# A change to a kernel

A Trainium2 kernel in raw Bass. Each change is traced through the code before it is run; then its result is given, and at the end why.

## The inputs

From the reference program:

~~~python
kernel_name = 'mk_conv_attn_hybrid_d2_conv_nhwc128_r2_5cfb89'
~~~

The reference program's inputs, by name, type and shape:

~~~text
x: float32 [2, 32, 32, 64]
L0_conv_norm1_g: float32 [64]
L0_conv_norm1_b: float32 [64]
L0_conv_qkv_w: float32 [64, 192]
L0_conv_qkv_b: float32 [192]
L0_conv_rpb: float32 [4, 13, 13]
L0_conv_proj_w: float32 [64, 64]
L0_conv_proj_b: float32 [64]
L0_conv_norm2_g: float32 [64]
L0_conv_norm2_b: float32 [64]
L0_conv_fc1_w: float32 [64, 256]
L0_conv_fc1_b: float32 [256]
L0_conv_fc2_w: float32 [256, 64]
L0_conv_fc2_b: float32 [64]
L1_attn_Wq: float32 [64, 512]
L1_attn_Wk: float32 [64, 512]
L1_attn_Wv: float32 [64, 512]
L1_attn_Wu: float32 [512, 64]
L1_attn_bu: float32 [64]
L1_ffn_ffn_w1: float32 [33, 19, 64, 256]
L1_ffn_ffn_b1: float32 [33, 19, 256]
L1_ffn_ffn_w2: float32 [33, 19, 256, 64]
L1_ffn_ffn_b2: float32 [33, 19, 64]
L1_ffn_wq: float32 [33, 19, 64, 64]
L1_ffn_wk: float32 [33, 19, 64, 64]
L1_ffn_wv: float32 [33, 19, 64, 64]
L1_ffn_wo: float32 [33, 19, 64, 64]
L1_ffn_attn_mask: bool [33, 19]
L1_ffn_ffn_mask: bool [33, 19]
~~~

## The kernel

This version passes the check below. Parts that the changes do not touch are left out, as marked.

~~~python
from contextlib import ExitStack
import numpy as np
import concourse.bass as bass
from concourse import mybir
F32 = mybir.dt.float32
F16 = mybir.dt.float16
I32 = mybir.dt.int32
U8 = mybir.dt.uint8
ALU = mybir.AluOpType
ACT = mybir.ActivationFunctionType
AX = mybir.AxisListType
P = 128
B, HH, WW, C = 2, 32, 32, 64
TOK = HH * WW
NT = TOK // P
BLK = 512
NB = TOK // BLK
EPS = 1e-5
NEG = -1e30
NH0, WIN = 4, 7
# ... lines 21 to 24 left out
NTILE = B * NT
UN0 = NTILE * NH0
NH1 = 8
NPAIR = NH1 // 2
QT = BLK // P
NG = B * NPAIR * NB
UNITS = NG * NT
# ... lines 32 to 35 left out
LN = 6
# ... lines 37 to 44 left out
def key_chunks(t):
    first, rows, kind = window_keys(t)
    at, n = first * WW, rows * WW
    out = []
    while n > 0:
# ... lines 50 to 52 left out
        at, n = at + k, n - k
    return out
VTILES = [(WW + P * j, min(P, TOK - WW - P * j)) for j in range(NT)] + [(0, P), (P, 3 * WW)]
LAG_SUM, LAG_DRAIN, LAG_PROJ, LAG_WEIGH = 6, 7, 8, 9
# ... lines 57 to 60 left out
AHEAD, LAG_VAL = 11, 2
Y_PHASE, PIECE_PHASE, SHIFT_PHASE = 2, 4, 6
def build(nc, a, out):
    ctx = ExitStack()
    with ctx:
        def sb(name, shape, dt=F32):
            return ctx.enter_context(nc.sbuf_tensor(name, shape, dt))
        def sem(name):
            return ctx.enter_context(nc.semaphore(name))
        PS = ctx.enter_context(nc.psum_tensor("PS", [P, 8, 512], F32))
# ... lines 71 to 88 left out
        fb1 = sb("fb1", [P, 2])
# ... lines 90 to 95 left out
        mix = sb("mix", [P, NPAIR, 2, C])
        wqk = sb("wqk", [P, 2, NH1, 2, C], F16)
        xall = sb("xall", [P, B * NT, C])
# ... lines 99 to 113 left out
        most = sb("most", [P, 2, QT, 2, 2])
# ... lines 115 to 161 left out
        G0 = [part_of_PT(2, TOK), prob[:, 0:2, :]]
        xT = part_of_PT(B, TOK)[0:C + 1]
        V0 = part_of_PT(B, NT + 2, NH0, 32)
        wT = part_of_PT(3, NPAIR, 2, C)
# ... lines 166 to 176 left out
        consts_made = sem("consts_made")
# ... lines 178 to 187 left out
        def core(name):
            return {k: sem(f"{name}_{k}") for k in
                    ("scored", "biased", "maxed", "exped", "inverted", "scaled", "lo_turned", "hi_turned",
                     "lo_drained", "hi_drained", "out_summed", "out_drained", "y_filled", "y_drained")}
        c0 = core("nat")
        side_filled = sem("side_filled")
        side_drained = {"act": sem("side_drained_by_scalar"), "dve": sem("side_drained_by_vector")}
# ... lines 195 to 198 left out
        biased = sem("nat_residual_biased")
        summed = sem("nat_heads_summed")
        attended = sem("nat_residual_made")
        c1 = {k: sem(f"glob_{k}") for k in
              ("tried", "tried_max", "scored", "exped", "out_summed", "out_drained", "y_filled", "y_drained")}
        most_joined = sem("glob_most_joined")
# ... lines 205 to 210 stand in the diff
        piece_filled = sem("glob_piece_filled")
        piece_high = sem("glob_piece_high_made")
        piece_drained = sem("glob_piece_drained")
        weighed = sem("glob_weighed")
# ... lines 215 to 242 left out
        def plan(img, what, banks, who):
            for n, bank in enumerate(banks):
                SIDE.append(((what, img, n), bank, who[n]))
        for img in range(B):
            plan(img, "x", ((0, 1), (2, 3))[img], ("act", "dve"))
            plan(img, "q", (2, 3), ("dve", "dve"))
            plan(img, "k", ((0, 1), (2, 3))[img], ("dve", "dve"))
            plan(img, "v", (2, 3), ("dve", "dve"))
        plan(0, "wT", (2, 3, 2), ("dve",) * 3)
# ... lines 252 to 259 stand in the diff
        split = [key for key, _, _ in SIDE if key[0] in "qka"]
        def side_bank(key):
            return PS[:, SIDE[order[key]][1], :]
        def side_wait(e, key):
            n = order[key]
            who = SIDE[n][2]
# ... lines 266 to 277 stand in the diff
            nf = e.alloc_register("fed")
            nu = e.alloc_register("updates")
            for r in (na, nf, nu):
                e.reg_mov(r, 0)
# ... lines 282 to 322 left out
                r = start - i + WIN - 1
                part = slice(WW * di, WW * (di + 1))
                emit(di, copy(tabs[kind][part, :, start - first:start - first + WIN, :], toff[:, :, r:r + WIN, :], *args))
        def group(g):
# ... lines 327 to 333 stand in the diff
            return PS[:, 6 + (g + 1) % 2, :]
# ... lines 335 to 342 stand in the diff
            bu, bg = base(n), base(ngroups)
            def score(u):
                g, lane, qt = u // GRP, u % 2, (u % GRP) // 2
# ... lines 346 to 348 left out
                for part in range(2):
                    for j in range(NB):
                        mm = pe.matmul(scores2[u % 2][:, j * BLK:(j + 1) * BLK], qS[:, part, lane, q0:q0 + P],
                                       kS[:, lane, j * BLK:(j + 1) * BLK], start=(part == 0), stop=(part == 1))
                mm.then_inc(s["scored"], 1)
            def turn(u):
                pe.wait_ge(s["scaled"], bu + (u + 1))
                for half, bank, filled, drained in ((0, LO, "lo_turned", "lo_drained"),
# ... lines 357 to 363 left out
                    tr.then_inc(s[filled], 1)
# ... lines 365 to 393 left out
        def _(pe):
            def fill(key, mms):
                n = order[key]
                before = [m for m in range(n) if SIDE[m][1] == SIDE[n][1]]
                if before:
                    side_wait(pe, SIDE[before[-1]][0])
                mms(side_bank(key)).then_inc(side_filled, 1)
            def turn_norm(what, img, k, twice=False, blocks=range(NB)):
                pe.wait_ge(normed, k)
                for blk in blocks:
                    def tr(bank):
                        for j in range(QT):
                            t = blk * QT + j
                            n, src = (P, V[:, img * NT + t, :]) if twice else (C, xn[:, (k - 1) % 2, t, :])
                            m = pe.transpose(bank[0:n, j * P:(j + 1) * P], src, ident[:, :])
                        return m
                    fill((what, img, blk), tr)
            def queries_keys(what, img):
                w = wqk0[:, "qk".index(what)].rearrange("c h l d -> c (h l d)")
                for blk in range(NB):
                    if what == "q":
                        side_wait(pe, ("x", img, blk))
                    fill((what, img, blk), lambda bank: pe.matmul(
                        bank, w, xT[:, img, blk * BLK:(blk + 1) * BLK],
                        start=True, stop=True))
            def value_tiles(img):
                for n, tiles in enumerate((range(NT), range(NT, NT + 2))):
                    def go(bank):
                        for m, j in enumerate(tiles):
                            t0, k = VTILES[j]
                            mm = pe.matmul(bank[0:k, m * C:(m + 1) * C], xT[:, img, t0:t0 + k], wqkv[:, 2, :],
# ... lines 425 to 434 stand in the diff
                def go(bank):
                    for t in tiles:
                        for half in range(2):
                            mm = pe.matmul(bank[:, t * C:(t + 1) * C], G0[img][:, half, t * P:(t + 1) * P],
                                           fc2[:, half, :], start=(half == 0), stop=(half == 1))
# ... lines 440 to 445 stand in the diff
                    go(side_bank(("mlp", img, 0)))
            def turn_weights(n):
                def go(bank):
                    for pair in range(NPAIR):
                        m = pe.transpose(bank[:, pair * P:(pair + 1) * P],
                                         w1[:, n, 2 * pair:2 * pair + 2, :].rearrange("p h c -> p (h c)"), ident[:, :])
                    return m
                fill(("wT", 0, n), go)
            def mix_weights(lane):
                rows = slice(C * lane, C * lane + C)
                for n in range(2):
                    side_wait(pe, ("wT", 0, n))
                def go(bank):
                    for pair in range(NPAIR):
                        m = pe.matmul(bank[:, pair * C:(pair + 1) * C],
                                      wT[rows, 0, pair].rearrange("p a c -> p (a c)"), wT[rows, 1, pair, 0, :],
                                      start=True, stop=True)
                    return m
                fill(("mix", 0, lane), go)
            def fold_values():
                side_wait(pe, ("wT", 0, 2))
                def go(bank):
                    for pair in range(NPAIR):
                        for lane in range(2):
                            rows = slice(C * lane, C * lane + C)
                            m = pe.matmul(bank[rows, pair * C:(pair + 1) * C], wT[rows, 2, pair, 0, :],
                                          wu0[rows, pair, :], start=True, stop=True)
                    return m
                fill(("wu", 0, 0), go)
# ... lines 475 to 496 left out
            def nat_score(u):
                T, h = u // NH0, u % NH0
                img, t = T // NT, T % NT
                first, rows, kind = window_keys(t)
                if u >= 2:
                    pe.wait_ge(c0["biased"], u - 1)
                if u == UN0 // B:
                    side_wait(pe, ("k", 1, 0))
                    side_wait(pe, ("k", 1, 1))
                keep_busy(PS[:, u % 2, :])
                hr = slice(32 * h, 32 * h + 32)
                for part in range(2):
                    mm = pe.matmul(PS[:, u % 2, 0:rows * WW], q0S[hr, img, part, t * P:(t + 1) * P],
                                   k0S[hr, img, first * WW:(first + rows) * WW],
                                   start=(part == 0), stop=(part == 1))
                mm.then_inc(c0["scored"], 1)
            def nat_turn(u):
                pe.wait_ge(c0["exped"], u + 1)
                half = ("lo", "hi")[u % 2]
                bank = (LO, HI)[u % 2]
                if u >= 2:
                    pe.wait_ge(c0[half + "_drained"], u // 2)
                keep_busy(bank)
                for n, (_, k, _) in enumerate(key_chunks(u // NH0 % NT)):
                    tr = pe.transpose(bank[:, n * P:(n + 1) * P], prob[:, u % 3, n * P:(n + 1) * P], ident[:, :])
                tr.then_inc(c0[half + "_turned"], 1)
            def nat_values(T):
                for half in ("lo", "hi"):
                    pe.wait_ge(c0[half + "_drained"], NH0 // 2 * (T + 1))
                if T == NT:
                    side_wait(pe, ("v", 1, 1))
                if T >= 1:
                    pe.wait_ge(c0["out_drained"], T)
                chunks = key_chunks(T % NT)
                for n, (_, k, slot) in enumerate(chunks):
                    for h in range(NH0):
                        mm = pe.matmul(OB[32 * h:32 * h + 32, 0:P], V0[0:k, T // NT, slot, h, :],
                                       PT0[0:k, (T * NH0 + h) % (2 * NH0), n, :],
                                       start=(n == 0), stop=(n == len(chunks) - 1))
                mm.then_inc(c0["out_summed"], 1)
            def nat_project(T):
                if T:
                    pe.wait_ge(c0["y_drained"], T)
                pe.wait_ge(c0["out_drained"], T + 1)
                pe.matmul(YB[:, 0:NH0 * C + NH0], OT0[:, T % 2, :], pw0[:, :], start=True, stop=True)\
                  .then_inc(c0["y_filled"], 1)
            def project(n, bank):
                g, lane = PIECES[n]
                _, pair, blk, _ = group(g)
                for part in range(2):
# ... lines 547 to 600 stand in the diff
                qt, half = u // 2, u % 2
                if a:
                    pe.wait_ge(c1["tried_max"], a)
                if u == 0:
                    pe.wait_ge(piece_drained, 2 * (g + 1))
                q0 = toks.start + qt * P
                k0 = img * TOK + half * BLK
                for lane, keys in enumerate((aS, aH)):
                    rows = slice(C * lane, C * lane + C)
                    mm = pe.matmul(PS[:, 2 + lane, :], qS[rows, 0, lane, q0:q0 + P], keys[rows, k0:k0 + BLK],
                                   start=True, stop=True)
                mm.then_inc(c1["tried"], 1)
            def scores(t):
                g, kt = divmod(t, NT)
                img, _, _, toks = group(g)
                if kt == 0:
# ... lines 617 to 624 stand in the diff
                        mm = pe.matmul(PS[:, score_banks(t) + lane, :], aS[:, k0:k0 + P], qS[:, part, lane, toks],
                                       start=(part == 0), stop=(part == 1))
                mm.then_inc(c1["scored"], 1)
            def glob_values(v):
                g, kt = divmod(v, NT)
                img = group(g)[0]
# ... lines 631 to 640 stand in the diff
                    if g == (ROW_T + 3) // NT:
                        pe.wait_ge(control_ready, 1)
                    if g >= 2:
                        pe.wait_ge(c1["y_drained"], 2 * (g - 1))
                for lane in range(2):
                    cols = slice(C * lane, C * lane + C)
                    mm = pe.matmul(PS[cols, 6 + g % 2, :], V[:, img * NT + kt, cols], PT[:, g % 2, lane, kt, :],
                                   start=(kt == 0), stop=(kt == NT - 1))
                if kt == NT - 1:
                    mm.then_inc(c1["out_summed"], 1)
            def head_outputs(g, half):
                pair = group(g)[1]
                if half == 0:
                    pe.wait_ge(c1["out_drained"], g + 1)
                else:
                    pe.wait_ge(c1["y_drained"], 2 * g + 1)
# ... lines 657 to 661 left out
                mm.then_inc(c1["y_filled"], 1)
            def turn_shift(g):
                pe.wait_ge(shift_made, g + 1)
                pe.wait_ge(piece_drained, min(2 * (g + 3), 2 * NG))
                if g >= 2:
                    pe.wait_ge(c1["y_drained"], 2 * (g - 1))
# ... lines 668 to 673 left out
            def turn_state(blk, bank):
                which = ("lo", "hi")[blk % 2]
                for j in range(QT):
                    m = pe.transpose(bank[0:C, j * P:(j + 1) * P], xn[:, blk // NB, (blk % NB) * QT + j, :], ident[:, :])
# ... lines 678 to 683 stand in the diff
                    scores(t)
                if 0 <= t + AHEAD < UNITS:
                    try_scores(t + AHEAD)
                if 0 <= t - LAG_VAL < UNITS:
                    glob_values(t - LAG_VAL)
# ... lines 689 to 720 stand in the diff
                if t == STATE_T:
                    pe.wait_ge(normed, 3 * B + 1)
                    pe.wait_ge(shift_drained, 2 * (STATE_T // NT + 2))
                    turn_state(0, small_bank(STATE_T // NT))
# ... lines 725 to 727 left out
                if t == ROW_T:
                    pe.wait_ge(shift_drained, 2 * (ROW_T // NT + 2))
# ... lines 730 to 814 left out
        def act_attention(act, s, base, ngroups):
            n = GRP * ngroups
            bu, bg = base(n), base(ngroups)
            for i in range(n + LAG_YD):
                if i < n:
# ... lines 820 to 822 left out
                    act.activation(prob[:, i % 3, :], scores2[i % 2], ACT.Exp, bias=negm[:, i % 4:i % 4 + 1],
                                   scale=1.0, accum_out=rsum[:, i % 4:i % 4 + 1]).then_inc(s["exped"], 1)
# ... lines 825 to 835 left out
        def _(act):
# ... lines 837 to 851 left out
            def drain(key, out, func, **kw):
                act.wait_ge(side_filled, order[key] + 1)
                n = out.shape[0]
                ins = act.activation(out, side_bank(key)[0:n, :], func, **kw)
                ins.then_inc(*((side_high, 1) if key in split else (side_drained["act"], 1)))
            def drain_x(img, what, col):
                dst = xT[0:C, img, :] if what == "x" else yT[img]
                drain((what, img, 0), dst[:, 0:BLK], ACT.Identity, scale=norm[:, col:col + 1],
                      bias=norm[:, col + 1:col + 2])
# ... lines 861 to 866 left out
            def drain_h(img, blk):
                for half in range(2):
                    drain(("h", img, 2 * blk + half), G0[img][:, half, blk * BLK:(blk + 1) * BLK], ACT.Gelu,
                          bias=fb1[:, half:half + 1], scale=1.0)
            def drain_a(img, blocks=range(NB)):
                for blk in blocks:
                    key = ("a", img, blk)
# ... lines 874 to 891 left out
            def high_part(piece, bank, scales=(None, 1.0 / C), made=piece_high):
                what, lane, blk = piece
                if what == "v":
                    half = QT // 2
                    ins = act.activation(V[:, blk * QT:blk * QT + half, :],
                                         bank[:, 0:half * P].rearrange("p (t c) -> p t c", t=half), ACT.Copy)
                else:
                    dst = kS[:, lane] if what == "k" else qS[:, 0, lane]
                    ins = act.activation(dst[:, blk * BLK:(blk + 1) * BLK], bank, ACT.Copy,
                                         scale=scales["kq".index(what)])
                ins.then_inc(made, 1)
            def high_query(n, bank):
                g, lane = PIECES[n]
                act.wait_ge(piece_filled, n + 1)
                act.activation(qS[:, 0, lane, group(g)[3]], bank, ACT.Copy, scale=1.0 / C).then_inc(piece_high, 1)
# ... lines 907 to 912 left out
            for i in range(UN0 + LAG_DRAIN - NH0 + 1):
                if i < UN0:
# ... lines 915 to 919 left out
                    act.activation(prob[:, i % 3, 0:w], sbias[:, i % 3, 0:w], ACT.Exp,
                                   bias=negm[:, i % 4:i % 4 + 1], scale=-1.0).then_inc(c0["exped"], 1)
                u = i - 2
                if 0 <= u < UN0 and u % 2 == 0:
                    act.wait_ge(c0["lo_turned"], u // 2 + 1)
                    nat_drain(act.activation, ACT.Copy, LO, u).then_inc(c0["lo_drained"], 1)
                if i >= LAG_DRAIN and (i - LAG_DRAIN) % NH0 == 0:
                    T = (i - LAG_DRAIN) // NH0
                    act.wait_ge(c0["out_summed"], T + 1)
                    act.activation(OT0[:, T % 2, :], OB[:, 0:P], ACT.Copy).then_inc(c0["out_drained"], 1)
                if i == at_step["x", 1][1]:
                    drain_x(1, "x", 0)
# ... lines 932 to 939 left out
                if i == at_step["wu", 0][1]:
                    drain_values()
                if i == at_step["y", 0][1]:
                    drain_x(0, "y", 2)
                if i == at_step["h", 0][1]:
                    drain_h(0, 0)
                if i == at_step["H", 0][1]:
# ... lines 947 to 955 stand in the diff
            for t in STEPS:
                g, phase = divmod(t, NT)
                if 0 <= t < UNITS:
                    act.wait_ge(c1["scored"], t + 1)
                    b0 = score_banks(t)
                    act.activation(PT[:, g % 2, :, phase, :], PS[:, b0:b0 + 2, :], ACT.Exp).then_inc(c1["exped"], 1)
                if 1 <= g <= NG and phase == 1:
                    act.wait_ge(c1["out_summed"], g)
# ... lines 964 to 984 stand in the diff
                    drain_a(1, (1,))
                if t == STATE_T:
                    drain_state(0, small_bank(STATE_T // NT))
# ... lines 988 to 995 left out
            def attend(na, step, slot):
# ... lines 997 to 999 left out
                twice = ws[:, :, :].rearrange("c n (o d) -> c n o d", o=1).to_broadcast([C, 3, 2, C])
                for rows in (slice(0, C), slice(C, P)):
                    act.activation(wsS[rows, 0], twice, ACT.Copy).then_inc(routed_high, 1)
# ... lines 1003 to 1006 left out
                act.wait_ge(c2["y_drained"], base(N2["y"]) + N2["y"])
            def feed(nf, step, slot):
# ... lines 1009 to 1019 left out
                for two, bank in enumerate((LO, HI)):
                    act.wait_ge(ffn_out_filled, act.snap(nf * 2) + (two + 1))
                    act.activation(aT[:, 2 * two * BLK:(2 * two + 1) * BLK], bank[0:C, :], ACT.Identity,
                                   bias=b2s[0:C, 0:1], scale=1.0).then_inc(rf["lo_drained"], 1)
            scan(act, attend, feed, None)
        @block.gpsimd
        def _(pool):
# ... lines 1027 to 1079 left out
            def split_weights():
                side_wait(pool, ("mix", 0, 1))
                twice = mix[:, :, :, :].rearrange("p n l (o c) -> p (n l) o c", o=1).to_broadcast([P, NH1, 2, C])
# ... lines 1083 to 1131 left out
        def _(dve):
# ... lines 1133 to 1136 left out
            def moment(k, x, n):
# ... lines 1138 to 1153 left out
            def moments(k, x):
                for n in range(LN):
                    moment(k, x, n)
# ... lines 1157 to 1167 left out
            def filled(key):
                dve.wait_ge(side_filled, order[key] + 1)
                return side_bank(key)
            def tiles_of(img):
                return slice(img * NT, (img + 1) * NT)
            def drain_x(img, what, col):
                bank = filled((what, img, 1))
                dst = xT[0:C, img, :] if what == "x" else yT[img]
                dve.tensor_scalar(dst[:, BLK:TOK], bank[0:C, :], norm[:, col:col + 1], norm[:, col + 1:col + 2],
                                  ALU.mult, ALU.add).then_inc(side_drained["dve"], 1)
# ... lines 1178 to 1199 left out
            def low_part(piece, bank, scales=(None, 1.0 / C), done=piece_drained):
                what, lane, blk = piece
                toks = slice(blk * BLK, (blk + 1) * BLK)
                if what == "v":
                    half = QT // 2
# ... lines 1205 to 1213 left out
            def weigh_heads(T):
# ... lines 1215 to 1219 left out
                dve.tensor_tensor(yh[:, T % YH], YB[:, 0:NH0 * C].rearrange("p (h c) -> p h c", h=NH0),
                                  rinv0[:, T % 2, :].rearrange("p (h o) -> p h o", o=1).to_broadcast([P, NH0, C]),
                                  ALU.mult).then_inc(c0["y_drained"], 1)
            def add_mlp(img):
# ... lines 1224 to 1226 left out
                dve.tensor_tensor(x1, xb[:, tiles_of(img), :], bank.rearrange("p (t c) -> p t c", t=NT), ALU.add)\
                   .then_inc(side_drained["dve"], 1)
                side_wait(dve, ("mlp", img, 0))
                dve.tensor_tensor(x2[:, tiles_of(img), :], x1, rows(bu1[:, :]), ALU.add).then_inc(biased, 1)
            def drain_a(img, blocks=range(NB)):
                for blk in blocks:
                    toks = slice(img * TOK + blk * BLK, img * TOK + (blk + 1) * BLK)
                    dve.tensor_tensor(aS[C:P, toks], split_bank(("a", img, blk))[C:P, :], aH[C:P, toks], ALU.subtract)\
                       .then_inc(side_drained["dve"], 1)
            def centre_weights(n):
                bank = filled(("wT", 0, n)).rearrange("p (m c) -> p m c", c=C)
                dve.tensor_copy(wT0[:, n, :], bank[:, :, 0]).then_inc(weights_first, 1)
                dve.wait_ge(weights_first, n + 1)
                dve.tensor_tensor(wT[:, n].rearrange("p n a c -> p (n a) c"), bank, bc(wT0[:, n, :], 2 * NPAIR), ALU.subtract)\
                   .then_inc(side_drained["dve"], 1)
            def low_query(n, bank):
                g, lane = PIECES[n]
                toks = group(g)[3]
# ... lines 1245 to 1250 stand in the diff
            dve.wait_ge(bias_expanded, 1)
            dve.wait_ge(consts_made, 2)
            n = NH0 * REL
            for bank in range(4):
                j0, k = 9 * bank, min(9, WW - 9 * bank)
                last = dve.tensor_tensor(tall[:, :, j0:j0 + k].rearrange("p n j -> p j n"),
                                         PS[0:WW, 4 + bank, 0:k * n].rearrange("p (j n) -> p j n", n=n),
# ... lines 1258 to 1261 left out
            drain_x(0, "x", 0)
# ... lines 1263 to 1266 left out
            dve.tensor_reduce(low_rows[:, :], second, AX.XY, ALU.add, negate=True).then_inc(low_rows_made, 1)
# ... lines 1268 to 1270 left out
            dve.wait_ge(consts_made, 3)
# ... lines 1272 to 1276 left out
            for i in range(UN0 + LAG_WEIGH - NH0 + 1):
                if i == (NT - 1) * NH0:
                    dve.wait_ge(last_table_made, ROWS)
                if i < UN0:
                    _, nrows, kind = window_keys(i // NH0 % NT)
# ... lines 1282 to 1285 left out
                    dve.tensor_tensor_reduce(sbias[:, i % 3, 0:w], PS[:, i % 2, 0:w],
                                             tabs[kind][:, i % NH0, :, :].rearrange("p a b -> p (a b)"),
                                             1.0, -3 * NEG, ALU.add, ALU.min, negm[:, i % 4:i % 4 + 1])\
                       .then_inc(c0["biased"], 1)
                u = i - 2
                if 0 <= u < UN0 and u % 2 == 1:
                    dve.wait_ge(c0["hi_turned"], u // 2 + 1)
                    nat_drain(dve.tensor_copy, None, HI, u).then_inc(c0["hi_drained"], 1)
# ... lines 1294 to 1299 left out
                if i == at_step["x", 1][1]:
                    drain_x(1, "x", 0)
                if i == at_step["q", 1][1]:
                    drain_q(1)
                if i == at_step["k", 1][1]:
                    drain_k(1)
                if i == at_step["v", 1][1]:
                    drain_v(1)
                if i == at_step["wT", 0][1]:
                    centre_weights(0)
                    centre_weights(1)
                if i == at_step["wk", 0][1]:
# ... lines 1312 to 1319 stand in the diff
                    drain_x(0, "y", 2)
                if i == at_step["mlp", 0][1]:
                    add_mlp(0)
                if 0 < i - at_step["mlp", 0][1] <= LN // 2:
                    for n in range(2):
                        moment(4, xall[:, tiles_of(0), :], 2 * (i - at_step["mlp", 0][1] - 1) + n)
                if i == LN3_STEP:
# ... lines 1327 to 1340 stand in the diff
                                  most[:, g % 2, :, 1, :], ALU.min).then_inc(most_joined, 1)
                dve.wait_ge(most_joined, g + 1)
                dve.tensor_scalar(shift16[:, g % 2], most2[:, g % 2], 1.0 / KEYC, None, ALU.mult).then_inc(shift_made, 1)
            def weigh_outputs(g, half):
                dve.wait_ge(c1["y_filled"], 2 * g + half + 1)
                qts = slice(2 * half, 2 * half + 2)
# ... lines 1347 to 1349 left out
                dve.wait_ge(weighed, 4 * g + half + 1)
                dve.tensor_tensor(yw[:, qts], y[:, :, :, 0:C],
                                  w.rearrange("p t (l o) -> p t l o", o=1).to_broadcast([P, 2, 2, C]), ALU.mult)\
                   .then_inc(c1["y_drained"], 1)
            def add_outputs(g):
                img, _, blk, _ = group(g)
                part = x2[:, blk * QT:(blk + 1) * QT, :]
                dve.wait_ge(biased, 2 + img)
                dve.wait_ge(c1["y_drained"], 2 * g + 2)
                dve.tensor_tensor(part, part, yw[:, :, 0, :], ALU.add).then_inc(weighed, 1)
                dve.wait_ge(weighed, 4 * g + 3)
                dve.tensor_tensor(part, part, yw[:, :, 1, :], ALU.add).then_inc(weighed, 1)
# ... lines 1362 to 1416 left out
            def drain_state(img, bank):
                dve.wait_ge(r3["hi_filled"], img + 1)
                dve.tensor_copy(aT[:, img * TOK + BLK:(img + 1) * TOK], bank[0:C, :]).then_inc(r3["hi_drained"], 1)
            for t in STEPS:
                g, phase = divmod(t, NT)
# ... lines 1422 to 1432 stand in the diff
                    drain_a(1, (0,))
                if t == INPUT_T + 2:
                    drain_a(1, (1,))
# ... lines 1436 to 1440 left out
                if 0 <= t + AHEAD < UNITS:
                    greatest(t + AHEAD)
                if phase == PIECE_PHASE and 0 <= g + 1 < NG:
                    join_greatest(g + 1)
                if 1 <= g <= NG and phase == PIECE_PHASE + 1:
# ... lines 1446 to 1459 stand in the diff
                    key_table(t - KEY_T)
                if t == STATE_MOMENT_T:
                    dve.wait_ge(weighed, 4 * NG // B)
                if 0 <= t - STATE_MOMENT_T < LN:
                    moment(3 * B + 1, x2[:, tiles_of(0), :], t - STATE_MOMENT_T)
                if t == STATE_DIVIDE_T:
                    divide(3 * B + 1)
            dve.wait_ge(weighed, 4 * NG)
# ... lines 1468 to 1476 left out
            def attend(na, step, slot):
# ... lines 1478 to 1480 left out
                twice = ws[:, :, :].rearrange("c n (o d) -> c n o d", o=1).to_broadcast([C, 3, 2, C])
# ... lines 1482 to 1517 left out
        def _(sp):
# ... lines 1519 to 1590 left out
~~~

## The check

Each version is built for the chip and then run in the instruction-level simulator with its race detector on. The run must end, and the outputs must be finite and agree with the reference within bounds. A version can fail by a data race, a semaphore race, a deadlock, NaN or inf, wrong values, a read of memory that it has not written, or a refusal by the build. The simulator fills memory that was never written with NaN and refuses most reads of bytes that still belong to an earlier tile. The race detector takes semaphore waits and drains, with what follows from them, as order. Queue order serves between TensorE's matmuls and transposes, except in the row-tile case below; on another engine it does not order a compute instruction's write after an earlier compute instruction's read, whatever the distance. It also counts as data races, when nothing orders them, two engines on one PSUM bank and 32-partition quadrant, reads included; two matmuls from different row tiles of one tiling mode into one bank and quadrant; and two Pool instructions in which different Q7 cores both read or both write the same 16 partitions, the cores being counted from each operand's start partition. A wait on an engine's compute instruction covers its earlier compute instructions. Most reads of SBUF or PSUM bytes last written under another tensor's name are refused, padding included.

## Change 1, to the kernel above

~~~diff
--- before.py
+++ after.py
@@ -205,6 +205,7 @@
         shift_made = sem("glob_shift_made")
         shift_filled = sem("glob_shift_filled")
         shift_drained = sem("glob_shift_drained")
+        gelu_made = sem("glob_gelu_made")
         weights_loaded = sem("glob_weights_loaded")
         weights_split = sem("glob_weights_split")
         weights_first = sem("glob_weights_first")
@@ -252,8 +253,8 @@
         plan(0, "mix", (3, 2), ("act",) * 2)
         plan(0, "wu", (3,), ("act",))
         for img in range(B):
-            plan(img, "y", ((2, 3), (6, 7))[img], ("act", "dve"))
-            plan(img, "h", ((2, 3, 2, 3), (0, 1, 4, 5))[img], ("act",) * 4)
+            plan(img, "y", ((2, 3), (7, 7))[img], ("act", "dve"))
+            plan(img, "h", ((2, 3, 2, 3), (7, 6, 6, 6))[img], ("act", ("act", "dve")[img], "act", "act"))
             plan(img, "mlp", ((3,), (7,))[img], ("dve",))
             plan(img, "a", ((2, 3), (7, 7))[img], ("dve", "dve"))
         order = {key: n for n, (key, _, _) in enumerate(SIDE)}
@@ -266,12 +267,13 @@
             e.wait_ge(side_drained[who], sum(w == who for _, _, w in SIDE[:n + 1]))
         at_step = {("x", 1): (9, 10), ("q", 1): (12, 13), ("k", 1): (15, 16), ("v", 1): (19, 20),
                    ("wT", 0): (24, 25), ("wk", 0): (27, 28), ("mix", 0): (30, 31), ("wu", 0): (33, 34),
-                   ("y", 0): (47, 48), ("h", 0): (49, 50), ("H", 0): (51, 52), ("mlp", 0): (53, 57),
-                   ("a", 0): (63, 64)}
-        PIECE_STEPS = (65, 66)
+                   ("y", 0): (45, 46), ("h", 0): (47, 48), ("H", 0): (49, 50), ("mlp", 0): (51, 53),
+                   ("a", 0): (59, 60)}
+        PIECE_STEPS = ((61, 62), (64, 65), (66, 67))
+        TRY_STEP, STEP0 = 63, -5
         LN1_STEP = 1
         SUM_STEP = 39
-        LN2_STEP, LN3_STEP = SUM_STEP + LN + 1, at_step["mlp", 0][1] + LN // 2 + 2
+        LN2_STEP, LN3_STEP = SUM_STEP + LN // 2 + 2, at_step["mlp", 0][1] + LN // 2 + 2
         def scan(e, attend, feed, after, ahead=None):
             word = e.alloc_register("word")
             na = e.alloc_register("attended")
@@ -327,7 +329,7 @@
             img, pair, b = g // (NPAIR * NB), g // NB % NPAIR, g % NB
             return img, pair, img * NB + b, slice(g % 4 * BLK, (g % 4 + 1) * BLK)
         PIECES = [(g, lane) for g in range(NG) for lane in range(2)]
-        STEPS = range(-AHEAD, UNITS + 6)
+        STEPS = range(STEP0, UNITS + 6)
         def score_banks(t):
             return (0, 4)[t % 2]
         def small_bank(g):
@@ -335,8 +337,8 @@
         ROUTED = [(what, lane, b) for what in ("k", "q") for lane in range(2) for b in range(NB)]
         ROUTED += [("v", None, b) for b in range(NB)]
         N_SPLIT, N_FSPLIT = 4 + len(ROUTED), 2 + B * NB
-        MOMENT_T, DIVIDE_T, TURN_T, HIDDEN_T = -10, -8, -7, -6
-        MLP_T, MOMENT2_T, DIVIDE2_T, INPUT_T, KEY_T = 7, 9, 14, 23, 27
+        MOMENT_T, DIVIDE_T, TURN_T, HIDDEN_T, GELU_T = -2, 5, 7, (9, 15, 16, 17), 18
+        MLP_T, MOMENT2_T, DIVIDE2_T, INPUT_T, KEY_T = 23, 26, 33, 39, 45
         STATE_MOMENT_T, STATE_DIVIDE_T, STATE_T, ROW_T = 70, 77, 79, 87
         def pe_attention(pe, s, base, ngroups, y_of):
             n = GRP * ngroups
@@ -425,10 +427,11 @@
                                            start=True, stop=True)
                         return mm
                     fill(("v", img, n), go)
-            def hidden(img, blk):
-                side_wait(pe, ("y", img, blk))
-                for half in range(2):
-                    fill(("h", img, 2 * blk + half), lambda bank: pe.matmul(
+            def hidden(img, parts):
+                for n in parts:
+                    blk, half = n // 2, n % 2
+                    side_wait(pe, ("y", img, blk))
+                    fill(("h", img, n), lambda bank: pe.matmul(
                         bank, fc1[:, half * P:(half + 1) * P], yT[img][:, blk * BLK:(blk + 1) * BLK],
                         start=True, stop=True))
             def mlp(img, tiles):
@@ -440,6 +443,8 @@
                     return mm
                 if tiles[0] == 0:
                     side_wait(pe, ("h", img, 3))
+                    if img:
+                        pe.wait_ge(gelu_made, 1)
                 if tiles[-1] == NT - 1:
                     go(side_bank(("mlp", img, 0))).then_inc(side_filled, 1)
                 else:
@@ -547,54 +552,6 @@
                     m = pe.matmul(bank, wqk[:, part, pair * 2 + lane, :, :].rearrange("p a c -> p (a c)"),
                                   aS[:, blk * BLK:(blk + 1) * BLK], start=(part == 0), stop=(part == 1))
                 m.then_inc(piece_filled, 1)
-            pe.wait_ge(consts_made, 3)
-            nat_score(0)
-            nat_score(1)
-            for i in range(UN0 + LAG_PROJ - NH0 + 1):
-                if i + 2 < UN0:
-                    nat_score(i + 2)
-                if 1 <= i <= UN0:
-                    nat_turn(i - 1)
-                if i >= LAG_SUM and (i - LAG_SUM) % NH0 == 0 and (i - LAG_SUM) // NH0 < NTILE:
-                    nat_values((i - LAG_SUM) // NH0)
-                if i >= LAG_PROJ and (i - LAG_PROJ) % NH0 == 0:
-                    nat_project((i - LAG_PROJ) // NH0)
-                if i == at_step["x", 1][0]:
-                    turn_norm("x", 1, 2)
-                if i == at_step["q", 1][0]:
-                    queries_keys("q", 1)
-                if i == at_step["k", 1][0]:
-                    queries_keys("k", 1)
-                if i == at_step["v", 1][0]:
-                    value_tiles(1)
-                if i == at_step["wT", 0][0]:
-                    pe.wait_ge(weights_loaded, 16 * 8)
-                    turn_weights(0)
-                    turn_weights(1)
-                if i == at_step["wk", 0][0]:
-                    turn_weights(2)
-                    mix_weights(0)
-                if i == at_step["mix", 0][0]:
-                    mix_weights(1)
-                if i == at_step["wu", 0][0]:
-                    fold_values()
-                if i == at_step["y", 0][0]:
-                    turn_norm("y", 0, 3)
-                if i == at_step["h", 0][0]:
-                    hidden(0, 0)
-                if i == at_step["H", 0][0]:
-                    hidden(0, 1)
-                if 0 <= i - at_step["mlp", 0][0] < NT // 2:
-                    mlp(0, range(2 * (i - at_step["mlp", 0][0]), 2 * (i - at_step["mlp", 0][0]) + 2))
-                if i == at_step["a", 0][0]:
-                    turn_norm("a", 0, 4, twice=True)
-                if i == PIECE_STEPS[0]:
-                    pe.wait_ge(weights_split, 1)
-                    pe.wait_ge(c0["biased"], UN0)
-                    side_wait(pe, ("a", 0, 0))
-                    side_wait(pe, ("a", 0, 1))
-                    for n in range(2):
-                        project(n, PS[:, n, :])
             def try_scores(a):
                 g, u = divmod(a, NT)
                 img, _, _, toks = group(g)
@@ -617,8 +574,6 @@
                     pe.wait_ge(shift_drained, 2 * (g + 1))
                 if t >= 2:
                     pe.wait_ge(c1["exped"], t - 1)
-                if t == 0:
-                    side_wait(pe, ("h", 1, 3))
                 k0 = img * TOK + kt * P
                 for part in range(2):
                     for lane in range(2):
@@ -631,10 +586,9 @@
                 pe.wait_ge(c1["exped"], v + 1)
                 if kt == 0:
                     pe.wait_ge(piece_drained, min(2 * (g + 3), 2 * NG))
-                    if g == 1:
-                        side_wait(pe, ("mlp", 1, 0))
-                    if g == 3:
-                        side_wait(pe, ("a", 1, 1))
+                    for key, at in ((("h", 1, 0), 1), (("h", 1, 3), 2), (("mlp", 1, 0), 3), (("a", 1, 1), 5)):
+                        if g == at:
+                            side_wait(pe, key)
                     if g == (STATE_T + 3) // NT:
                         pe.wait_ge(r3["lo_drained"], 1)
                         pe.wait_ge(r3["hi_drained"], 1)
@@ -678,6 +632,60 @@
                 m.then_inc(r3[which + "_filled"], 1)
             def show_row(bank=YB):
                 pe.transpose(bank[0:1, 0:C], aT[:, 0:1], ident[0:C, 0:C]).then_inc(row_turned, 1)
+            pe.wait_ge(consts_made, 3)
+            nat_score(0)
+            nat_score(1)
+            for i in range(UN0 + LAG_PROJ - NH0 + 1):
+                if i + 2 < UN0:
+                    nat_score(i + 2)
+                if 1 <= i <= UN0:
+                    nat_turn(i - 1)
+                if i >= LAG_SUM and (i - LAG_SUM) % NH0 == 0 and (i - LAG_SUM) // NH0 < NTILE:
+                    nat_values((i - LAG_SUM) // NH0)
+                if i >= LAG_PROJ and (i - LAG_PROJ) % NH0 == 0:
+                    nat_project((i - LAG_PROJ) // NH0)
+                if i == at_step["x", 1][0]:
+                    turn_norm("x", 1, 2)
+                if i == at_step["q", 1][0]:
+                    queries_keys("q", 1)
+                if i == at_step["k", 1][0]:
+                    queries_keys("k", 1)
+                if i == at_step["v", 1][0]:
+                    value_tiles(1)
+                if i == at_step["wT", 0][0]:
+                    pe.wait_ge(weights_loaded, 16 * 8)
+                    turn_weights(0)
+                    turn_weights(1)
+                if i == at_step["wk", 0][0]:
+                    turn_weights(2)
+                    mix_weights(0)
+                if i == at_step["mix", 0][0]:
+                    mix_weights(1)
+                if i == at_step["wu", 0][0]:
+                    fold_values()
+                if i == at_step["y", 0][0]:
+                    turn_norm("y", 0, 3)
+                if i == at_step["h", 0][0]:
+                    hidden(0, (0, 1))
+                if i == at_step["H", 0][0]:
+                    hidden(0, (2, 3))
+                if 0 <= i - at_step["mlp", 0][0] < 2:
+                    mlp(0, range(4 * (i - at_step["mlp", 0][0]), 4 * (i - at_step["mlp", 0][0]) + 4))
+                if i == at_step["a", 0][0]:
+                    turn_norm("a", 0, 4, twice=True)
+                for x, (at, _) in enumerate(PIECE_STEPS):
+                    if i == at:
+                        if x == 0:
+                            pe.wait_ge(weights_split, 1)
+                            side_wait(pe, ("a", 0, 0))
+                            side_wait(pe, ("a", 0, 1))
+                        else:
+                            pe.wait_ge(c0["biased"], UN0)
+                            pe.wait_ge(piece_drained, 2 * x)
+                        for lane in range(2):
+                            project(2 * x + lane, PS[:, (2, 0, 0)[x] + lane, :])
+                if TRY_STEP <= i < TRY_STEP + AHEAD + STEP0:
+                    try_scores(i - TRY_STEP)
             for t in STEPS:
                 g, phase = divmod(t, NT)
                 if 0 <= t < UNITS:
@@ -689,32 +697,27 @@
                 if 1 <= g <= NG and phase in (Y_PHASE, Y_PHASE + 1):
                     head_outputs(g - 1, phase - Y_PHASE)
                 n = 2 * (g + 3) + phase - PIECE_PHASE
-                if phase in (PIECE_PHASE, PIECE_PHASE + 1) and 4 <= n < 2 * NG:
+                if phase in (PIECE_PHASE, PIECE_PHASE + 1) and 6 <= n < 2 * NG:
                     pe.wait_ge(piece_drained, n)
                     if g >= 1:
                         pe.wait_ge(c1["y_drained"], 2 * g)
-                    if g == -1:
-                        side_wait(pe, ("y", 1, 1))
                     project(n, small_bank(g))
                 if phase == SHIFT_PHASE and 0 <= g + 1 < NG:
+                    if g < 0:
+                        pe.wait_ge(c0["out_drained"], NTILE)
+                        pe.wait_ge(c0["y_drained"], NTILE)
                     turn_shift(g + 1)
-                if t == -AHEAD + 2:
-                    for n in (2, 3):
-                        pe.wait_ge(piece_drained, n)
-                        project(n, PS[:, n - 2, :])
+                if t in (TURN_T, HIDDEN_T[1], MLP_T, INPUT_T):
+                    pe.wait_ge(shift_drained, 2 * (t // NT + 2))
                 if t == TURN_T:
-                    pe.wait_ge(c0["out_drained"], NTILE)
-                    pe.wait_ge(c0["y_drained"], NTILE)
-                    turn_norm("y", 1, 5)
-                if t == HIDDEN_T:
-                    pe.wait_ge(piece_drained, 4)
-                    hidden(1, 0)
-                    hidden(1, 1)
+                    turn_norm("y", 1, 5, blocks=(0,))
+                if t == TURN_T + 1:
+                    turn_norm("y", 1, 5, blocks=(1,))
+                if t in HIDDEN_T:
+                    hidden(1, (HIDDEN_T.index(t),))
                 if t == MLP_T:
-                    pe.wait_ge(shift_drained, 2 * (MLP_T // NT + 2))
                     mlp(1, range(NT))
                 if t == INPUT_T:
-                    pe.wait_ge(shift_drained, 2 * (INPUT_T // NT + 2))
                     turn_norm("a", 1, 6, twice=True, blocks=(0,))
                 if t == INPUT_T + 1:
                     turn_norm("a", 1, 6, twice=True, blocks=(1,))
@@ -947,9 +950,10 @@
                     drain_h(0, 1)
                 if i == at_step["a", 0][1]:
                     drain_a(0)
-                if i == PIECE_STEPS[1]:
-                    for n in range(2):
-                        high_query(n, PS[:, n, :])
+                for x, (_, at) in enumerate(PIECE_STEPS):
+                    if i == at:
+                        for lane in range(2):
+                            high_query(2 * x + lane, PS[:, (2, 0, 0)[x] + lane, :])
             def drain_state(img, bank):
                 act.wait_ge(r3["lo_filled"], img + 1)
                 act.activation(aT[:, img * TOK:img * TOK + BLK], bank[0:C, :], ACT.Copy).then_inc(r3["lo_drained"], 1)
@@ -964,21 +968,23 @@
                     act.activation(OT[:, (g - 1) % 2, :], PS[:, 6 + (g - 1) % 2, :], ACT.Copy)\
                        .then_inc(c1["out_drained"], 1)
                 n = 2 * (g + 3) + phase - PIECE_PHASE
-                if phase in (PIECE_PHASE, PIECE_PHASE + 1) and 4 <= n < 2 * NG:
+                if phase in (PIECE_PHASE, PIECE_PHASE + 1) and 6 <= n < 2 * NG:
                     high_query(n, small_bank(g))
                 if phase == SHIFT_PHASE and 0 <= g + 1 < NG:
                     act.wait_ge(shift_filled, g + 2)
                     for lane in range(2):
                         act.activation(qS[0:1, 0, lane, group(g + 1)[3]], small_bank(g)[C * lane:C * lane + 1, :],
                                        ACT.Copy).then_inc(shift_drained, 1)
-                if t == -AHEAD + 2:
-                    for n in (2, 3):
-                        high_query(n, PS[:, n - 2, :])
                 if t == TURN_T:
                     drain_x(1, "y", 2)
-                if t == HIDDEN_T:
-                    drain_h(1, 0)
-                    drain_h(1, 1)
+                if t in HIDDEN_T and t != HIDDEN_T[1]:
+                    n = HIDDEN_T.index(t)
+                    drain(("h", 1, n), G0[1][:, n % 2, n // 2 * BLK:(n // 2 + 1) * BLK], ACT.Identity,
+                          bias=fb1[:, n % 2:n % 2 + 1], scale=1.0)
+                if t == GELU_T:
+                    side_wait(act, ("h", 1, 1))
+                    side_wait(act, ("h", 1, 3))
+                    act.activation(G0[1], G0[1], ACT.Gelu).then_inc(gelu_made, 1)
                 if t == INPUT_T:
                     drain_a(1, (0,))
                 if t == INPUT_T + 1:
@@ -1245,6 +1251,11 @@
                 dve.wait_ge(piece_high, n + 1)
                 dve.scalar_tensor_tensor(qS[:, 1, lane, toks], bank, 1.0 / C, qS[:, 0, lane, toks],
                                          ALU.mult, ALU.subtract).then_inc(piece_drained, 1)
+            def greatest(a):
+                g, u = divmod(a, NT)
+                dve.wait_ge(c1["tried"], a + 1)
+                dve.tensor_reduce(most[:, g % 2, u // 2, u % 2, :], PS[:, 2:4, :], AX.X, ALU.max, negate=True)\
+                   .then_inc(c1["tried_max"], 1)
             dve.wait_ge(x_loaded[0], 16)
             moments(1, xall[:, tiles_of(0), :])
             divide(1)
@@ -1312,8 +1323,9 @@
                     centre_weights(2)
                 if i == SUM_STEP:
                     dve.wait_ge(attended, NT)
-                if 0 < i - SUM_STEP <= LN:
-                    moment(3, xall[:, tiles_of(0), :], i - SUM_STEP - 1)
+                if 0 < i - SUM_STEP <= LN // 2:
+                    for n in range(2):
+                        moment(3, xall[:, tiles_of(0), :], 2 * (i - SUM_STEP - 1) + n)
                 if i == LN2_STEP:
                     divide(3)
                 if i == at_step["y", 0][1]:
@@ -1327,14 +1339,12 @@
                     divide(4, twice=True)
                 if i == at_step["a", 0][1]:
                     drain_a(0)
-                if i == PIECE_STEPS[1]:
-                    for n in range(2):
-                        low_query(n, PS[:, n, :])
-            def greatest(a):
-                g, u = divmod(a, NT)
-                dve.wait_ge(c1["tried"], a + 1)
-                dve.tensor_reduce(most[:, g % 2, u // 2, u % 2, :], PS[:, 2:4, :], AX.X, ALU.max, negate=True)\
-                   .then_inc(c1["tried_max"], 1)
+                for x, (_, at) in enumerate(PIECE_STEPS):
+                    if i == at:
+                        for lane in range(2):
+                            low_query(2 * x + lane, PS[:, (2, 0, 0)[x] + lane, :])
+                if TRY_STEP <= i < TRY_STEP + AHEAD + STEP0:
+                    greatest(i - TRY_STEP)
             def join_greatest(g):
                 dve.wait_ge(c1["tried_max"], NT * (g + 1))
                 dve.tensor_tensor(most2[:, g % 2].rearrange("p l q -> p q l"), most[:, g % 2, :, 0, :],
@@ -1422,11 +1432,13 @@
                 if 1 <= g <= NG and phase in (Y_PHASE + 1, Y_PHASE + 2):
                     weigh_outputs(g - 1, phase - Y_PHASE - 1)
                 n = 2 * (g + 3) + phase - PIECE_PHASE - 1
-                if phase in (PIECE_PHASE + 1, PIECE_PHASE + 2) and 4 <= n < 2 * NG:
+                if phase in (PIECE_PHASE + 1, PIECE_PHASE + 2) and 6 <= n < 2 * NG:
                     low_query(n, small_bank(g))
-                if t == -AHEAD + 3:
-                    for n in (2, 3):
-                        low_query(n, PS[:, n - 2, :])
+                if t == TURN_T + 2:
+                    drain_x(1, "y", 2)
+                if t == HIDDEN_T[1] + 1:
+                    dve.tensor_scalar(G0[1][:, 1, 0:BLK], filled(("h", 1, 1)), fb1[:, 1:2], None, ALU.add)\
+                       .then_inc(side_drained["dve"], 1)
                 if t == MLP_T + 1:
                     add_mlp(1)
                 if t == INPUT_T + 1:
@@ -1446,14 +1458,12 @@
                     add_outputs(g - 1)
                 if t == MOMENT_T:
                     dve.wait_ge(attended, NTILE)
-                    moments(5, xall[:, tiles_of(1), :])
+                if 0 <= t - MOMENT_T < LN:
+                    moment(5, xall[:, tiles_of(1), :], t - MOMENT_T)
                 if t == DIVIDE_T:
                     divide(5)
-                if t == TURN_T:
-                    drain_x(1, "y", 2)
-                if 0 <= t - MOMENT2_T < LN // 2:
-                    for n in range(2):
-                        moment(6, xall[:, tiles_of(1), :], 2 * (t - MOMENT2_T) + n)
+                if 0 <= t - MOMENT2_T < LN:
+                    moment(6, xall[:, tiles_of(1), :], t - MOMENT2_T)
                 if t == DIVIDE2_T:
                     divide(6, twice=True)
                 if 0 <= t - KEY_T < 7:
~~~

### Trace

1. Hunks in order.
- New semaphore `gelu_made`.
- Image 1's `y` goes to banks 7,7 and `h` to 7,6,6,6, with `h` part 1 drained by Vector.
- `at_step`, `PIECE_STEPS`, `TRY_STEP`, `STEP0` and `LN2_STEP` move.
- `STEPS` starts at -5.
- The `*_T` constants move.
- `hidden` takes parts; `mlp` waits on `gelu_made`.
- The natural loop moves below the definitions and gains pieces 2..5 and tries 0..5.
- `scores(0)` loses its wait on h(1,3); `glob_values` gets waits at g = 1, 2, 3, 5.
- The main PE loop loses pieces 2..5 and spreads image 1's side work.
- ScalarE: the piece drains move, `h` is drained with Identity, then one Gelu over `G0[1]`.
- VectorE: `greatest` moves up, moments are spread out, and there is a new add for h(1,1).

2. Sizes: NT=8, NTILE=16, UN0=64, NG=16, UNITS=128. The natural loops run i to 68 (PE), 67 (ScalarE) and 69 (VectorE). Pieces need PE 61, 64, 66 and drains 62, 65, 67; all lie in range. Tries run while `TRY_STEP <= i < TRY_STEP + AHEAD + STEP0`, so i = 63..68 and a = 0..5. At t=-5 the main loop gives `t + AHEAD` = 6. No try is skipped or doubled.

3. Do pieces 0,1 in banks 2,3 collide with anything? PE step 61 waits on a(0,0) and a(0,1), the last side users, drained at VectorE step 60. Try 0 at PE 63 rewrites banks 2,3 after `pe.wait_ge(piece_drained, 2 * (g + 1))` = 2, which VectorE reaches at 62. Pieces 2,3 take banks 0,1 at step 64 after `biased` 64 (VectorE i=63). Pieces 4,5 take the same banks after `piece_drained` 4 (VectorE 65). Banks are ordered.

4. Is there a cycle in the tail of that loop? PE 64 waits on `tried_max` 1 for try 1; VectorE does `greatest(0)` at 63, needing PE 63 only. VectorE 65 needs `piece_high` from ScalarE 65, which needs PE 64. PE 66 runs `nat_values(15)`, needing `lo_drained` 32 (ScalarE 64) and `hi_drained` 32 (VectorE 65). PE 68 runs `nat_project(15)`, needing `out_drained` 16 (ScalarE 67, before that step's piece) and `y_drained` 15 (VectorE 65). VectorE 68 does `greatest(5)` from PE 68. Every wait looks back or sideways to something issued earlier, so no cycle.

5. Earlier steps. `moment(3)` runs two per step at 40..42, `divide(3)` at 44, the turn at 45. `mlp(0)` runs tiles 0..3 at 51 and 4..7 at 52; the latter increments `side_filled`, and VectorE adds at 53. `moment(4)` runs at 54..56, `divide` at 58, `a` at 59. Side order matches `SIDE`.

6. Start of the main loop. Pieces now begin at n=6 (g=0, t=4), in agreement with six made earlier. `join_greatest(0)` at t=-4 waits `tried_max` 8; `greatest(7)` is issued in that same step before it. `turn_shift(0)` at t=-2 writes bank 6 after `out_drained` 16, `y_drained` 16, `shift_made` 1 and `piece_drained` 6. That also frees bank 7 and banks 0,1.

7. Does removing `side_wait(pe, ("h", 1, 3))` from `scores(0)` expose banks 0,1,4,5? Image 1's `h` no longer uses them. Banks 0,1 are free by `piece_drained` 6. LO and HI are released because `nat_values(15)` waited on both drains at 32. Nothing printed still needs the removed wait for those banks.

8. Bank 6/7 windows. Group g writes `6 + g % 2` from t=8g+2 to 8g+9; `small_bank(g)` is the other one.
- t=7,8: y in bank 7, after `shift_drained` 4. y(1,1) waits for y(1,0)'s ScalarE drain through `before`.
- t=9: h0 in bank 7 waits y(1,1), VectorE t=9.
- t=10: group 1 starts bank 7 after h(1,0).
- t=15: h1 in bank 6, no earlier `SIDE` user, but `shift_drained` 6 was waited; `turn_shift(2)` had waited for pieces and y.
- t=16,17: h2 and h3, each waiting its predecessor.
- t=18: group 2 takes bank 6 after h(1,3).
- t=23: mlp in bank 7, group 3 at t=26 waits it.
- t=39,40: `a` in bank 7, group 5 at t=42 waits a(1,1).
Each window closes with a printed wait before the bank's next group.

9. Do the counts in `side_drained` match? VectorE drains y(1,1) at 9, h(1,1) at 16, mlp at 24, a at 40 and 41. ScalarE drains y(1,0) at 7, h0 at 9, h2 at 16, h3 at 17. Both follow `SIDE`. "h" is not in "qka", so `drain` increments `side_drained`, not `side_high`.

10. Could VectorE's t=16 drain block PE? PE t=16 issues scores, try 27 and values before h2, and try 27 needs `greatest(26)` from VectorE t=15. VectorE drains h1, then `greatest(27)`. No cycle. At t=9 the pattern is the same.

11. `G0[1]` is `prob[:, 0:2, :]`. The quarters written are (half 0, blk 0), (1, 0), (0, 1), (1, 1), so nothing is unwritten. The Gelu at t=18 waits h(1,1) from VectorE and h(1,3) from ScalarE itself, so a same-engine read-after-write is not left to queue order. `mlp(1)` waits `gelu_made` 1. The natural transposes of `prob` precede each `side_filled` wait. Adding the bias first and applying Gelu in a second instruction computes the same function. The Trainium skill (ScalarE: Activation LUTs) makes the table switch a matter of time only. The new VectorE add reads one PSUM tensor with a per-partition scalar, which is legal.

12. Is image 1's normalisation ready? `moment(5)` runs t=-2..3 after `attended` 16, `divide(5)` at 5, and PE t=7 waits `normed` 5. `moment(6)` runs 26..31 after the add at 24; `divide(6)` at 33; the turn at 39. Group 8's pieces start at t=44, after the t=42 wait; its tries start at t=53. The delayed image 1 stays ahead of its consumers.

13. `add_outputs(0)` at t=13 waits `biased` 2, while `add_mlp(1)` moved from t=8 to t=24. Does it now wait for that? The target is `2 + img`, so image 1 wants 3 while `add_mlp` supplies two. One further increment must exist in unseen lines; the pattern fits it preceding image 0, leaving 2 after `add_mlp(0)`. Printed lines show no dependence on image 1.

14. Where does `yT[1]` live? Its life moves from t=-7..-6 to t=7..17, when `PT` is in use. Its definition is left out, so overlap with `PT` cannot be decided. `yT[img]` takes the image as its first index, as the list `G0` does, so separate placement by image is possible.

15. Weighing. Counts, bank windows and wait directions all close. The riskiest new access is h1..h3 in bank 6 between groups 0 and 2, closed by `shift_drained` before it and `side_wait(pe, key)` at g=2 after it. The remaining doubt is the longer lives of `yT[1]` and `G0[1]` in storage whose other users are not printed; wrong values or a race would follow there. The forecast is a pass.

Verdict before the run: it passes the check (chance of passing: 79 in 100).

### Result

The version passed the check. It also gave the right result on a Trainium2 chip.

## Why change 1 passed

A near version deadlocked:

~~~text
DeadlockException: Deadlock detected!
simulate(): machine quiescent with 30 timeline(s) still parked — deadlock:
  core 0 I-1178: parked on SemWait { wait: SyncWait { sync_type: semaphore, id: 144, ant_name: Some("glob_tried_max"), wait_mode: sem_ge_imm, wait_value: Some(6), wait_reg: None }, receive_overhead_ns: 29 }
  core 0 I-4155: parked on SemWait { wait: SyncWait { sync_type: semaphore, id: 153, ant_name: Some("glob_shift_filled"), wait_mode: sem_ge_imm, wait_value: Some(1), wait_reg: None }, receive_overhead_ns: 8 }
[cut]
~~~

From that version to this one:

~~~diff
--- before.py
+++ after.py
@@ -270,5 +270,5 @@
                    ("y", 0): (45, 46), ("h", 0): (47, 48), ("H", 0): (49, 50), ("mlp", 0): (51, 53),
                    ("a", 0): (59, 60)}
-        PIECE_STEPS = ((61, 62), (65, 66), (67, 68))
+        PIECE_STEPS = ((61, 62), (64, 65), (66, 67))
         TRY_STEP, STEP0 = 63, -5
         LN1_STEP = 1
@@ -685,5 +685,5 @@
                         for lane in range(2):
                             project(2 * x + lane, PS[:, (2, 0, 0)[x] + lane, :])
-                if TRY_STEP <= i:
+                if TRY_STEP <= i < TRY_STEP + AHEAD + STEP0:
                     try_scores(i - TRY_STEP)
             for t in STEPS:
@@ -1344,5 +1344,5 @@
                         for lane in range(2):
                             low_query(2 * x + lane, PS[:, (2, 0, 0)[x] + lane, :])
-                if TRY_STEP <= i:
+                if TRY_STEP <= i < TRY_STEP + AHEAD + STEP0:
                     greatest(i - TRY_STEP)
             def join_greatest(g):
~~~

The easiest place to break was the tail of the natural loop, where the engines stop at different trips. `range(UN0 + LAG_PROJ - NH0 + 1)` ends PE at 68, `range(UN0 + LAG_DRAIN - NH0 + 1)` ends ScalarE at 67, and `LAG_WEIGH` ends VectorE at 69. A drain step named in `PIECE_STEPS` must come up on both ScalarE and VectorE. `PIECE_STEPS = ((61, 62), (64, 65), (66, 67))` puts the last drain on ScalarE's last trip.

The near version's `(67, 68)` asked for step 68. ScalarE never reaches it, so `high_query(4)` and `high_query(5)` are never issued. VectorE at 68 runs `low_query(4)` before `greatest(5)` and waits `piece_high` 5 for ever, so `glob_tried_max` stays at 5. The parked wait for 6 is likely PE's `try_scores(6)` at t=-5. The wait on `glob_shift_filled` 1 is likely ScalarE, already at t=-2.

VectorE's new bound also matters: with only `TRY_STEP <= i`, trip 69 would issue `greatest(6)`, and t=-5 would issue it again (not run). On PE the bound changes nothing, since 68 gives a=5 either way. The rule, that a wait needs an increment that is issued, follows from the code and the message.

The trace in hindsight. The forecast was right. Step 2 decided it: with the printed trip ranges, "drains 62, 65, 67; all lie in range" holds, with ScalarE's 67 exactly at its limit, though the step did not single that out. Step 4 then followed the tail's waits correctly. Step 13 rested on a guess about an unseen increment of `biased`, and step 14 left the place of `yT[1]` open. The pass shows neither stops this version in the simulator, and the chip run gave the right result, but the unseen lines stay unread. Step 15 called bank 6 the riskiest access, while the near version broke on ScalarE's trip count.

To carry over. When work is moved into the last trips of a loop that each engine runs to its own length, compute each engine's last index and check that every step number used there is reached by every engine that must drain or signal it, and that work continued in a second loop is issued once.
